# A change to a kernel

A Trainium2 kernel in Tile for eight cores. Each change is traced through the code before it is run; then its result is given, and at the end why.

## The inputs

From the reference program:

~~~python
kernel_name = 'mk_adj_preln_d1_adj_512_03c6d8'
_drawn_inputs = setup_float32
def setup_float32(seed: int = 0):
    np.random.seed(seed)
    _w = jnp.asarray
    def _rec_inputs():
        import jax
        import jax.numpy as jnp
        _gk = jax.random.key(0)
        x = 7.34e-05 + 1 * jax.random.normal(jax.random.fold_in(_gk, 1), (16, 1024, 512), jnp.float32)
        _w = (1.0 + jnp.arange(1024, dtype=jnp.float32)) ** -0.5
        _w = _w / _w.mean()
        _pij = jnp.clip(0.015625 * _w[:, None] * _w[None, :], 0.0, 1.0)
        _a = jax.random.uniform(jax.random.fold_in(_gk, 2), (1024, 1024)) < _pij
        _a = jnp.logical_or(_a, jnp.swapaxes(_a, -1, -2))
        _a = jnp.logical_or(_a, jnp.eye(1024, dtype=bool))
        _af = _a.astype(jnp.float32)
        adj = _af
        return x, adj
    x, adj = _rec_inputs()
    def _L0_gnn_setup():
        import jax, jax.numpy as jnp
        import numpy as np
        B, N, D, H = (16, 1025, 512, 8)
        LN_EPS = 1e-05
        def _make_mask(key, n):
            n_proto = n - 1
            adj = jax.random.bernoulli(key, 0.03, (n_proto, n_proto)).astype(jnp.float32)
            adj = jnp.clip(adj + adj.T + jnp.eye(n_proto, dtype=jnp.float32), 0.0, 1.0)
            mask = jnp.zeros((n, n), dtype=jnp.float32)
            mask = mask.at[0, :].set(1.0).at[:, 0].set(1.0)
            mask = mask.at[1:, 1:].set(adj)
            return mask
        key = jax.random.key(0)
        ks = jax.random.split(key, 7)
        s = 1.0 / np.sqrt(D)
        return {'x': jax.random.normal(ks[0], (B, N, D), dtype=jnp.float32), 'w_qkv': jax.random.uniform(ks[1], (D, 3 * D), dtype=jnp.float32, minval=-s, maxval=s), 'w_proj': jax.random.uniform(ks[2], (D, D), dtype=jnp.float32, minval=-s, maxval=s), 'b_proj': jnp.zeros((D,), dtype=jnp.float32), 'ln_gamma': jnp.ones((D,), dtype=jnp.float32), 'ln_beta': jnp.zeros((D,), dtype=jnp.float32), 'attn_mask': _make_mask(ks[3], N)}
    _L0_gnn_all = _L0_gnn_setup()
    _L0_gnn_in = {k: v for k, v in _L0_gnn_all.items() if k in ('w_qkv', 'w_proj', 'b_proj', 'ln_gamma', 'ln_beta', )}
    del _L0_gnn_all
    return {
        "x": x,
        "adj": adj,
        "L0_gnn_w_qkv": _L0_gnn_in["w_qkv"],
        "L0_gnn_w_proj": _L0_gnn_in["w_proj"],
        "L0_gnn_b_proj": _L0_gnn_in["b_proj"],
        "L0_gnn_ln_gamma": _L0_gnn_in["ln_gamma"],
        "L0_gnn_ln_beta": _L0_gnn_in["ln_beta"],
    }
def setup_float32(seed=0):
    import zlib
    import numpy as np
    out = dict(_drawn_inputs(seed))
    spreads = {'L0_gnn_b_proj': (0.0, 0.1), 'L0_gnn_ln_gamma': (1.0, 0.2), 'L0_gnn_ln_beta': (0.0, 0.1)}
    factors = {}
    for name, (base, spread) in spreads.items():
        noise = np.random.default_rng([zlib.crc32(name.encode()), seed]).standard_normal(out[name].shape)
        drawn = base * np.exp(spread * noise) if base else spread * noise
        out[name] = jnp.asarray(drawn.astype(out[name].dtype))
    for name, factor in factors.items():
        out[name] = (out[name] * factor).astype(out[name].dtype)
    return out
def setup_inputs():
    return {k: jnp.asarray(v).astype(jnp.bfloat16) for k, v in setup_float32(0).items()}
~~~

## The kernel

This version passes the check below. Parts that the changes do not touch are left out, as marked.

~~~python
from contextlib import ExitStack
import concourse.bass as bass
import concourse.tile as tile
from concourse import mybir
from concourse.kernels.custom_comms.mesh import tile_mesh_allgather_device
from concourse.libnrt import ArmIdentity
from concourse.replica_groups import get_dma_mask_from_physical
BF = mybir.dt.bfloat16
F32 = mybir.dt.float32
I32 = mybir.dt.int32
U8 = mybir.dt.uint8
ALU = mybir.AluOpType
ACTF = mybir.ActivationFunctionType
ET = mybir.EngineType
P = 128
N = 1024
D = 512
H = 8
NB = 2
EPS = 1e-5
PREFIX = "L0_gnn_"
CHUNKS = [(0, 0, 512), (0, 512, 512), (1, 0, 256), (1, 256, 256), (1, 512, 128), (1, 640, 128), (1, 768, 128), (1, 896, 128)]
LAT = 150
QLEAD = -8
VLEAD = -1
GS = 1
EARLY = 0
WARM = 11
LNT = 0
PK0 = 2
PKL = 2
PST = 4
PST2 = 2
POOL_MT = (0, 1, 2, 3)
ORDER = (0, 4, 1, 5, 2, 6, 3, 7)
BUFS = dict(T=3, r=2, P=22, E=6, z=3, o=4, z2=3, osb4=2, osb2=2, osb1=4, ot=3)
def input_shard_spec():
    cores = ("core_a", "core_b", "hbm")
    return {"x": (cores, None, None), "adj": (None, cores)}
class Buf:
    def __init__(self, tag, make):
        self.tag, self.make, self.users, self.t = tag, make, [], None
class Task:
    def __init__(self, key, opts, emit, deps=(), allocs=(), uses=(), score=False):
        self.key, self.opts, self.emit, self.score = key, opts, emit, score
        self.allocs = list(allocs)
        self.deps = [d for d in deps if d is not None]
        for b in uses:
            b.users.append(self)
        self.end = self.start = self.eng = None
        self.lag = 0
def plan(tasks, bufs, pre):
# ... lines 53 to 55 left out
    order, ready, outs, left = [], [], {}, {}
# ... lines 57 to 68 left out
    t = 0
    def slot(tag, ahead=0):
        r = ring.setdefault(tag, [])
        i = len(r) + ahead - bufs.get(tag, 1)
# ... lines 73 to 82 left out
    def ready_at(k):
        m = k.base
        for b in k.allocs:
            a = slot(b.tag)
            if a is None:
                return None
            m = max(m, a + LAT)
        return m
    while ready:
        progress = True
        while progress:
# ... lines 94 to 102 left out
            for k in cands:
# ... lines 104 to 107 left out
                if e == "PE":
                    if k.score and not scoring:
# ... lines 110 to 115 left out
                        others = any(c is not k and not c.score and c.opts[0][0] == "PE" for c in cands)
                        if nxt is None and (others or free["ACT"] > t + 300):
                            continue
                    if not k.score and scoring and any(c.score for c in cands):
# ... lines 120 to 131 left out
                order.append(k)
                ready.remove(k)
                for c in outs.get(id(k), ()):
                    own = len(c.opts) == 1 and e == c.opts[0][0]
                    c.base = max(c.base, k.end + k.lag + (0 if k.score and c.score else 60 if own else LAT))
                    left[id(c)] -= 1
                    if not left[id(c)]:
                        ready.append(c)
                progress = True
        nxt = [f for f in free.values() if f > t]
        for k in ready:
            a = ready_at(k)
            if a is not None and a > t:
                nxt.append(a)
        if not nxt:
            if len(order) < len(tasks):
                raise RuntimeError("plan stuck")
            break
        t = min(nxt)
    return order
def careful(tc, ins, out):
# ... lines 153 to 156 left out
    with ExitStack() as es:
        const = es.enter_context(tc.sbuf_pool(name="f_const", bufs=1))
        work = es.enter_context(tc.sbuf_pool(name="f_work", bufs=2))
        dram = es.enter_context(tc.tile_pool(name="f_dram", bufs=1, space=bass.MemoryType.DRAM))
        ps_s = es.enter_context(tc.psum_pool(name="f_ps_s", bufs=2))
        ps_r = es.enter_context(tc.psum_pool(name="f_ps_r", bufs=1))
        mine = dram.tile([NB * N, D], BF, name="f_mine", addr_space="Local")
        every = dram.tile([8, NB * N, D], BF, name="f_every", addr_space="Local")
        adj_mine = dram.tile([N, P], BF, name="f_adj_mine", addr_space="Local")
        adj_all = dram.tile([8, N, P], BF, name="f_adj_all", addr_space="Local")
        nc.sync.dma_start(out=adj_mine[:], in_=adj[:, :])
        tile_mesh_allgather_device(tc, adj_all[:], adj_mine[:], replica_groups=[list(range(8))])
        ident = const.tile([P, P], BF, name="f_ident")
        nc.gpsimd.memset(ident[:], 1.0)
        nc.gpsimd.affine_select(out=ident[:], in_=ident[:], compare_op=ALU.is_equal, fill=0.0, base=0,
                                pattern=[[-1, P]], channel_multiplier=1)
        mhalf = const.tile([P, 1], F32, name="f_mhalf")
        nc.gpsimd.memset(mhalf[:], -0.5)
        wqkv = const.tile([P, 4, 3 * D], BF, name="f_wqkv")
        nc.sync.dma_start(out=wqkv[:], in_=w_qkv[:, :].rearrange("(k p) e -> p k e", p=P))
        wp = const.tile([P, 4, D], BF, name="f_wp")
        nc.sync.dma_start(out=wp[:], in_=w_proj[:, :].rearrange("(k p) e -> p k e", p=P))
        bb, gb, be = (const.tile([P, D], BF, name=f"f_vec{i}") for i in range(3))
        for t, v in zip((bb, gb, be), vin):
            nc.sync.dma_start(out=t[:], in_=v[None, :].to_broadcast([P, D]))
        def normalise(dst, src):
            st = work.tile([P, 6], F32, name="f_st", tag="f_st")
            mv = work.tile([P, 2], F32, name="f_mv", tag="f_mv")
            rs = work.tile([P, 1], F32, name="f_rs", tag="f_rs")
            nc.vector.bn_stats(out=st[:], in_=src)
            nc.vector.bn_aggr(out=mv[:], in_=st[:])
            nc.gpsimd.tensor_scalar(out=rs[:], in0=mv[:, 1:2], scalar1=EPS, scalar2=None, op0=ALU.add)
            nc.gpsimd.tensor_tensor(out=rs[:], in0=rs[:], in1=mhalf[:], op=ALU.pow)
            nc.vector.tensor_scalar(out=dst, in0=src, scalar1=mv[:, 0:1], scalar2=rs[:], op0=ALU.subtract, op1=ALU.mult)
        def flip(dst, src, n):
            for k in range(0, n, 4):
                pt = ps_r.tile([P, 4, P], BF, name="f_pt", tag="f_pt")
                for j in range(4):
                    nc.tensor.transpose(pt[:, j, :], src[:, (k + j) * P:(k + j + 1) * P], ident[:])
                nc.scalar.copy(out=dst[:, k:k + 4, :], in_=pt[:])
        for b in range(NB):
            hT = const.tile([P, 4, N], BF, name="f_hT", tag="f_hT")
            qT = const.tile([64, H, N], BF, name="f_qT", tag="f_qT")
            kT = const.tile([64, H, N], BF, name="f_kT", tag="f_kT")
            vt = const.tile([P, 8, D], BF, name="f_vt", tag="f_vt")
            for t in range(8):
                xt = work.tile([P, D], BF, name="f_x", tag="f_x")
                nc.sync.dma_start(out=xt[:], in_=x[b, t * P:(t + 1) * P, :])
                z = work.tile([P, D], BF, name="f_z", tag="f_z")
# ... lines 206 to 208 left out
            for h in range(H):
                for i, dst in ((0, qT), (1, kT)):
                    for half in range(2):
                        ps = ps_r.tile([P, 512], F32, name="f_psq", tag="f_ps")
                        c = i * D + h * 64
                        for k in range(4):
                            nc.tensor.matmul(ps[0:64, :], lhsT=wqkv[:, k, c:c + 64], rhs=hT[:, k, half * 512:half * 512 + 512],
                                             start=(k == 0), stop=(k == 3))
                        nc.vector.tensor_copy(out=dst[:, h, half * 512:half * 512 + 512], in_=ps[0:64, :])
            for t in range(8):
                ps = ps_r.tile([P, 512], F32, name="f_psv", tag="f_ps")
# ... lines 220 to 223 left out
            for t in range(8):
                ar = work.tile([P, N], BF, name="f_adj", tag="f_adj")
                nc.sync.dma_start(out=ar[:].rearrange("p (r c) -> p r c", r=8), in_=adj_all[:, t * P:(t + 1) * P, :].rearrange("r p c -> p r c"))
                drop = work.tile([P, N], F32, name="f_drop", tag="f_drop")
                nc.vector.tensor_scalar(out=drop[:], in0=ar[:], scalar1=0.0, scalar2=-3e38, op0=ALU.is_equal, op1=ALU.mult)
                osb = work.tile([P, D], BF, name="f_osb", tag="f_osb")
                for h in range(H):
                    S = ps_s.tile([P, N], F32, name="f_S", tag="f_S")
# ... lines 232 to 234 left out
                    sm = work.tile([P, N], F32, name="f_sm", tag="f_sm")
                    nc.vector.tensor_tensor(out=sm[:], in0=S[:], in1=drop[:], op=ALU.add)
                    mx = work.tile([P, 1], F32, name="f_mx", tag="f_mx")
                    nc.vector.tensor_reduce(out=mx[:], in_=sm[:], axis=mybir.AxisListType.X, op=ALU.max)
                    nc.vector.tensor_scalar(out=mx[:], in0=mx[:], scalar1=-0.125, scalar2=None, op0=ALU.mult)
                    pr = work.tile([P, N], BF, name="f_pr", tag="f_pr")
                    tot = work.tile([P, 1], F32, name="f_tot", tag="f_tot")
                    nc.scalar.activation(out=pr[:], in_=sm[:], func=ACTF.Exp, scale=0.125, bias=mx[:], accum_out=tot[:])
                    nc.vector.reciprocal(out=tot[:], in_=tot[:])
                    prT = work.tile([P, 8, P], BF, name="f_prT", tag="f_prT")
                    flip(prT, pr, 8)
                    po = ps_r.tile([P, 512], F32, name="f_po", tag="f_ps")
# ... lines 247 to 251 left out
                ot = work.tile([P, 4, P], BF, name="f_ot", tag="f_ot")
                flip(ot, osb, 4)
                ps = ps_r.tile([P, 512], F32, name="f_psp", tag="f_ps")
                for k in range(4):
                    nc.tensor.matmul(ps[:], lhsT=ot[:, k, :], rhs=wp[:, k, :], start=(k == 0), stop=(k == 3))
                o = work.tile([P, D], BF, name="f_o", tag="f_o")
                nc.vector.tensor_tensor(out=o[:], in0=ps[:], in1=bb[:], op=ALU.add)
                z = work.tile([P, D], BF, name="f_z2", tag="f_z")
                normalise(z[:], o[:])
                xt = work.tile([P, D], BF, name="f_x2", tag="f_x")
# ... lines 262 to 266 left out
                nc.sync.dma_start(out=mine[b * N + t * P:b * N + (t + 1) * P, :], in_=z[:])
        tile_mesh_allgather_device(tc, every[:], mine[:], replica_groups=[list(range(8))])
        for r in range(8):
            for b in range(NB):
                nc.sync.dma_start(out=out[2 * r + b, :, :], in_=every[r, b * N:(b + 1) * N, :])
def kernel(tc, ins, outs):
# ... lines 273 to 276 left out
    out = outs[0]
    place = {}
    for k in range(512):
        a = ArmIdentity(k, n=512)
        place[(k // 128, a.logical)] = a.pa
    def route(k, arm, rank):
        base = arm.logical - arm.logical % 8
        src, dst = place[(k // 128, base + rank)], place[(k // 128, base)]
        return dst, get_dma_mask_from_physical(src.phys, dst.phys)
    outer = ExitStack()
    keep = outer.enter_context(tc.sbuf_pool(name="keep", bufs=1))
    with ExitStack() as es:
        const = es.enter_context(tc.sbuf_pool(name="const", bufs=1))
        work = es.enter_context(tc.sbuf_pool(name="work", bufs=2))
        small = es.enter_context(tc.sbuf_pool(name="small", bufs=6))
        dram = es.enter_context(tc.tile_pool(name="dram", bufs=1, space=bass.MemoryType.DRAM))
        ps_s = es.enter_context(tc.psum_pool(name="ps_s", bufs=BUFS["T"]))
        ps_r = es.enter_context(tc.psum_pool(name="ps_r", bufs=BUFS["r"]))
        pieces = [(ci, j, min(nn, 256)) for ci, (_, _, nn) in enumerate(CHUNKS) for j in range(0, nn, 256)]
        land = [dram.tile([8, rows, D], BF, name=f"land{i}", addr_space="Local") for i, (_, _, rows) in enumerate(pieces)]
        flags = keep.tile([P, 8, 1], F32, name="flags")
        verdict = keep.tile([P, 1], I32, name="verdict")
        maskT = [const.tile([P, 8, 512], I32, name=f"maskT{g}") for g in range(2)]
        maskb = const.tile([P, 8, 512], U8, name="maskb")
        cc = es.enter_context(
            tc.collective(replica_groups=[list(range(8))], shared_outs=[z[:] for z in land] + [flags[:]] + [maskb[:], maskT[1][:]],
                          sems=len(pieces) + 3)
        )
        es.enter_context(tc.manual_schedule(engines={ET.PE, ET.Activation, ET.DVE, ET.Pool, ET.SP}))
        engs = {"PE": nc.tensor, "ACT": nc.scalar, "DVE": nc.vector, "POOL": nc.gpsimd, "SP": nc.sync}
        tasks = []
        def task(*a, **k):
            t = Task(*a, **k)
            tasks.append(t)
            return t
        def wbuf(tag, shape, dt=BF):
            return Buf(tag, lambda: work.tile(shape, dt, name=tag, tag=tag, bufs=BUFS[tag]))
        def rbuf(shape, dt=F32):
            return Buf("r", lambda: ps_r.tile(shape, dt, name="r", tag="r"))
        def cbuf(tag, shape):
            return Buf(tag, lambda: const.tile(shape, BF, name=tag, tag=tag))
        def arrival(ns):
            k = Task(0, [], None)
            k.end = ns
            return k
        ident = const.tile([P, P], BF, name="ident")
        nc.gpsimd.memset(ident[:], 1.0)
        nc.gpsimd.affine_select(
            out=ident[:], in_=ident[:], compare_op=ALU.is_equal, fill=0.0, base=0,
            pattern=[[-1, P]], channel_multiplier=1,
        )
        pid = nc.gpsimd.partition_id()
        kinds = const.tile([P, 8, 2], F32, name="kinds")
        keepv = const.tile([P, 2], F32, name="keepv")
        for r in range(8):
            nc.gpsimd.memset(kinds[:, r, 0:1], 1.0 if r in POOL_MT else -1.0)
            nc.gpsimd.memset(kinds[:, r, 1:2], -1.0 if r in POOL_MT else 1.0)
        nc.gpsimd.tensor_copy(out=keepv[:], in_=kinds[:, bass.ds(pid, 1), :].rearrange("p a b -> p (a b)"))
        idle = work.tile([P, 512], BF, name="idle", tag="z2", bufs=BUFS["z2"])
        nc.vector.memset(idle[:], 0.0)
        warm = ps_s.tile([P, 512], F32, name="T", tag="T")
        for _ in range(WARM):
            nc.tensor.matmul(warm[:], lhsT=idle[:, 0:P], rhs=idle[:], start=True, stop=True)
        mhalf = const.tile([P, 4], F32, name="mhalf")
        nc.gpsimd.memset(mhalf[:], -0.5)
        xs, xin = [[], []], [[], []]
        def load_x(b, q, eng, ns):
            t = const.tile([P, 2, D], BF, name=f"x{b}_{q}")
            eng.dma_start(out=t[:], in_=x[b, 256 * q:256 * q + 256, :].rearrange("(t p) d -> p t d", p=P))
            xs[b] += [t[:, 0, :], t[:, 1, :]]
            a = arrival(ns)
            xin[b] += [a, a]
        wq, win = {}, {}
        def load_w(i, h, eng, ns):
            t = const.tile([P, 4, 256], BF, name=f"w{i}{h}")
            eng.dma_start(out=t[:], in_=w_qkv[:, i * D + h * 256:i * D + h * 256 + 256].rearrange("(k p) e -> p k e", p=P))
            for c in range(2):
                wq[(i, 2 * h + c)] = t[:, :, c * P:(c + 1) * P]
                win[(i, 2 * h + c)] = arrival(ns)
        wp = const.tile([P, 4, D], BF, name="wp")
# ... lines 357 to 377 left out
        for nm, v in (("bb", b_proj), ("gb", gamma), ("be", beta)):
            t = const.tile([P, D], BF, name=nm)
# ... lines 380 to 387 left out
        wpin = arrival(20000)
        units, stream = [], []
        turns = [(ci, p) for ci in range(len(CHUNKS)) for p in range(4)]
        for ci, p in turns:
            b, n0, nn = CHUNKS[ci]
            g = 512 // nn
            last = ci == len(CHUNKS) - 1
            mts = (0, 1, 4, 5, 2, 3, 6, 7) if last else {1: ORDER, 2: (0, 1, 4, 5, 2, 3, 6, 7), 4: tuple(range(8))}[g]
            u = dict(ci=ci, b=b, n0=n0, nn=nn, p=p, P={}, first=len(stream))
            stream += [(u, list(mts[i:i + g])) for i in range(0, 8, g)]
            u["last"] = len(stream) - 1
            units.append(u)
        def need(b, p, half):
            return min(u["first"] for u in units if u["b"] == b and u["p"] == p and (u["n0"] >= 512) == (half == 1))
        hT = [Buf("hT0", lambda: const.tile([P, 4, N], BF, name="hT0", tag="hT0")), cbuf("hT1", [P, 4, N])]
        vt = [const.tile([P, 8, H, 65], BF, name=f"v{b}") for b in range(NB)]
        for b in range(NB):
            nc.gpsimd.memset(vt[b][:, :, :, 64:65], 1.0)
        def rstd(dst, var, n):
            ve = small.tile([P, n], F32, name="ve", tag=f"ve{n}")
            nc.gpsimd.tensor_scalar(out=ve[:], in0=var, scalar1=EPS, scalar2=None, op0=ALU.add)
            nc.gpsimd.tensor_tensor(out=dst, in0=ve[:], in1=mhalf[:, 0:n], op=ALU.pow)
        def copy(e, dst, src):
            if e == "ACT":
                nc.scalar.copy(out=dst, in_=src)
            else:
                nc.vector.tensor_copy(out=dst, in_=src)
        hin = {}
        lnst = {}
        ACT_STATS = ((0, 2),)
        EV = -1000
        def ln(b, t, key):
            q = (b, t // 2)
            if q in ACT_STATS:
                if t % 2 == 0:
                    return
                def sums(e):
                    lnst[q] = [const.tile([P, 2], F32, name=f"{nm}{b}_{t}") for nm in ("sm", "nm", "sq", "rs")]
                    for i in range(2):
                        nc.scalar.activation(out=wp[:, 0, :], in_=xs[b][t - 1 + i], func=ACTF.Copy, accum_out=lnst[q][0][:, i:i + 1])
                def mean(e):
                    nc.gpsimd.tensor_scalar(out=lnst[q][1][:], in0=lnst[q][0][:], scalar1=-1.0 / D, scalar2=None, op0=ALU.mult)
                def squares(e):
                    for i in range(2):
                        nc.scalar.activation(out=wp[:, 0, :], in_=xs[b][t - 1 + i], func=ACTF.Square,
                                             bias=lnst[q][1][:, i:i + 1], accum_out=lnst[q][2][:, i:i + 1])
                    while late_loads:
                        late_loads.pop(0)()
                def rs_(e):
                    ve = small.tile([P, 2], F32, name="ve", tag="ve2")
                    nc.gpsimd.tensor_scalar(out=ve[:], in0=lnst[q][2][:], scalar1=1.0 / D, scalar2=EPS, op0=ALU.mult, op1=ALU.add)
                    nc.gpsimd.tensor_tensor(out=lnst[q][3][:], in0=ve[:], in1=mhalf[:, 0:2], op=ALU.pow)
                s1 = task(key - 50, [("ACT", 1280)], sums, deps=[xin[b][t]])
                s2 = task(key - 50, [("POOL", 200)], mean, deps=[s1])
                s3 = task(key - 50, [("ACT", 1480)], squares, deps=[s2])
                r = task(key - 50, [("POOL", 950)], rs_, deps=[s3])
            else:
                def stats(e):
                    lnst[q] = (small.tile([P, 2, 6], F32, name="st", tag="st"),
                               small.tile([P, 2, 2], F32, name="mv", tag="mv"),
                               small.tile([P, 2], F32, name="rs", tag="rs"))
                    st, mv, rs = lnst[q]
                    for i in range(2):
                        nc.vector.bn_stats(out=st[:, i, :], in_=xs[b][t - 1 + i])
                    for i in range(2):
                        nc.vector.bn_aggr(out=mv[:, i, :], in_=st[:, i, :])
                if t % 2 == 0:
                    return
                s = task(key, [("DVE", 1400)], stats, deps=[xin[b][t]])
                def rs_(e):
                    rstd(lnst[q][2][:], lnst[q][1][:, :, 1], 2)
                r = task(key - 50, [("POOL", 950)], rs_, deps=[s])
            for tt in (t - 1, t):
                zb, pb = wbuf("z", [P, D]), rbuf([P, 4, P], BF)
                if b == 0 and tt >= LNT:
                    pb = Buf("T", lambda: ps_s.tile([P, 4, P], BF, name="T", tag="T"))
                def app(e, tt=tt, zb=zb):
                    if q in ACT_STATS:
                        nc.vector.tensor_scalar(
                            out=zb.t[:], in0=xs[b][tt], scalar1=lnst[q][1][:, tt % 2:tt % 2 + 1],
                            scalar2=lnst[q][3][:, tt % 2:tt % 2 + 1], op0=ALU.add, op1=ALU.mult)
                        return
                    st, mv, rs = lnst[q]
                    nc.vector.tensor_scalar(
                        out=zb.t[:], in0=xs[b][tt], scalar1=mv[:, tt % 2, 0:1], scalar2=rs[:, tt % 2:tt % 2 + 1],
                        op0=ALU.subtract, op1=ALU.mult)
                def tr(e, zb=zb, pb=pb):
                    for k in range(4):
                        nc.tensor.transpose(pb.t[:, k, :], zb.t[:, k * P:(k + 1) * P], ident[:])
                def ev(e, tt=tt, pb=pb):
                    dst = hT[b].t[:, :, tt * P:(tt + 1) * P]
                    if e == "ACT":
                        nc.scalar.activation(out=dst, in_=pb.t[:], func=ACTF.Relu)
                    else:
                        nc.vector.tensor_scalar(out=dst, in0=pb.t[:], scalar1=0.0, scalar2=None, op0=ALU.max)
                z = task(key - 20, [("DVE", 330)], app, deps=[r], allocs=[zb])
                x_ = task(key, [("PE", 430 if b == 0 else 270)], tr, deps=[z], allocs=[pb], uses=[zb])
                hin[(b, tt)] = task(EV + key, [("ACT", 480), ("DVE", 350)], ev, deps=[x_, hin.get((b, 0))],
                                    allocs=[hT[b]] if tt == 0 else [], uses=[pb])
                def xb(e, tt=tt):
                    engs[e].tensor_tensor(out=xs[b][tt], in0=xs[b][tt], in1=be[:], op=ALU.add)
                hin[("x", b, tt)] = task(need(b, 3, 0) + tt, [("POOL", 1110), ("DVE", 340)], xb, deps=[z, vin])
        d1 = need(1, 0, 0)
        for t in range(8):
# ... lines 492 to 494 left out
        def nz(e):
            nc.vector.tensor_scalar(out=adjl.t[:], in0=adjl.t[:], scalar1=0.0, scalar2=None, op0=ALU.is_equal)
        binary = task(-190, [("DVE", 330)], nz, deps=[adjin], uses=[adjl])
        mrd = []
        pb = rbuf([P, 8, P], BF)
        def mtr(e, pb=pb):
            for j in range(8):
                nc.tensor.transpose(pb.t[:, j, :], adjl.t[:, j, :], ident[:])
        turned = task(-400, [("PE", 540)], mtr, deps=[binary], allocs=[pb], uses=[adjl])
        for g in range(2):
            mb = wbuf("P", [P, 512], I32 if g else U8)
            got = maskT[1] if g else maskb
            def mev(e, g=g, mb=mb, pb=pb):
                src = pb.t[:, :, 64 * g:64 * g + 64]
                dst = mb.t[:].rearrange("p (a j) -> p j a", j=8)
                if g:
                    nc.scalar.activation(out=dst, in_=src, func=ACTF.Identity, scale=keepv[:, 1:2], bias=keepv[:, 0:1])
                else:
                    nc.scalar.activation(out=dst, in_=src, func=ACTF.Copy, scale=-1.0, bias=1.0)
            def mbc(e, g=g, mb=mb, got=got):
                sem = cc.sems[len(pieces) + 1 + g]
                cc.remote_dma_broadcast_einops(got[:], mb.t[:], remote_sem=sem,
                                               repeat="R p f -> S p R f")
                cc.wait_inc(sem, 16, acquire=[got[:]])
            a = task(-240 + g, [("ACT", 660 if g else 480)], mev, deps=[turned], allocs=[mb], uses=[pb])
            a = task(-300 + g, [("POOL", 1000)], mbc, deps=[a, vin if g else None], uses=[mb])
            a.lag = 13000 if g else 5000
            mrd.append(a)
        mrd = {1: [mrd[1]] * 8, 0: [mrd[0]] * 8}
        for mt in range(8):
            def wid(e, mt=mt):
                one = 1.0 if mt in POOL_MT else -1.0
                if e == "ACT":
                    nc.scalar.activation(out=maskT[0][:, mt, :], in_=maskb[:, mt, :], func=ACTF.Copy, scale=one)
                else:
                    engs[e].tensor_scalar(out=maskT[0][:, mt, :], in0=maskb[:, mt, :], scalar1=one, scalar2=None, op0=ALU.mult)
            mrd[0][mt] = task(ORDER.index(mt) - 2, [("DVE", 600), ("ACT", 480)], wid, deps=[mrd[0][mt]])
        qk, qkb = {}, {}
        for b in range(NB):
            for p in range(4):
                for which, half in ((1, 0), (0, 0), (1, 1), (0, 1)):
# ... lines 536 to 538 left out
                    def mm(e, b=b, p=p, which=which, half=half, pb=pb):
                        for k in range(4):
                            nc.tensor.matmul(pb.t[:], lhsT=wq[(which, p)][:, k, :],
                                             rhs=hT[b].t[:, k, half * 512:half * 512 + 512], start=(k == 0), stop=(k == 3))
                    def ev(e, pb=pb, ob=ob):
                        copy(e, ob.t[:], pb.t[:])
                    if (b, half) == (0, 0) and p < EARLY:
                        pb.tag, pb.make = "T", lambda: ps_s.tile([P, 512], F32, name="T", tag="T")
                        a = None
                        for c in range(2):
                            def part(e, c=c, p=p, which=which, pb=pb):
                                for k in range(4):
                                    nc.tensor.matmul(pb.t[:, c * 256:c * 256 + 256], lhsT=wq[(which, p)][:, k, :],
                                                     rhs=hT[0].t[:, k, c * 256:c * 256 + 256], start=(k == 0), stop=(k == 3))
                            a = task(key - 50, [("PE", 640)], part, deps=[win[(which, p)], a] + [hin[(0, 2 * c + i)] for i in range(2)],
                                     allocs=[] if c else [pb], uses=[hT[0]])
                    else:
                        a = task(key, [("PE", 1060)], mm, deps=[win[(which, p)]] + [hin[(b, 4 * half + i)] for i in range(4)],
                                 allocs=[pb], uses=[hT[b]])
                    qk[(b, p, which, half)] = task(EV + key, [("DVE", 620), ("ACT", 480)], ev, deps=[a], allocs=[ob], uses=[pb])
                    qkb[(b, p, which, half)] = ob
        vrd = {}
        for b in range(NB):
            for p in range(4):
                for g in range(2):
                    pb = rbuf([P, 4, P])
                    key = need(b, p, 0) + VLEAD + 2 * g
                    def mm(e, b=b, p=p, g=g, pb=pb):
                        for i in range(4):
                            for k in range(4):
                                nc.tensor.matmul(pb.t[:, i, :], lhsT=hT[b].t[:, k, (4 * g + i) * P:(4 * g + i + 1) * P],
                                                 rhs=wq[(2, p)][:, k, :], start=(k == 0), stop=(k == 3))
                    def ev(e, b=b, p=p, g=g, pb=pb):
                        copy(e, vt[b][:, 4 * g:4 * g + 4, 2 * p:2 * p + 2, 0:64],
                             pb.t[:].rearrange("p m (h d) -> p m h d", h=2))
                    a = task(key, [("PE", 1060)], mm, deps=[win[(2, p)]] + [hin[(b, 4 * g + i)] for i in range(4)],
                             allocs=[pb], uses=[hT[b]])
                    vrd[(b, p, g)] = task(EV + key, [("DVE", 620), ("ACT", 480)], ev, deps=[a], uses=[pb])
        prev = None
        for s, (u, mts) in enumerate(stream):
            b, n0, nn, p, ci = u["b"], u["n0"], u["nn"], u["p"], u["ci"]
            g, qh = len(mts), n0 // 512
            T = Buf("T", lambda: ps_s.tile([P, 2, 512], F32, name="T", tag="T"))
            E, Pt = wbuf("E", [P, 512, 2]), wbuf("P", [P, 512, 2])
            khs = sorted({mt // 4 for mt in mts})
            def sc(e, b=b, p=p, n0=n0, nn=nn, qh=qh, mts=mts, T=T):
                qb = qkb[(b, p, 0, qh)].t
                for i, mt in enumerate(mts):
                    kb = qkb[(b, p, 1, mt // 4)].t
                    mo = (mt % 4) * P
                    for a in range(2):
                        r = slice(64 * a, 64 * a + 64)
                        nc.tensor.matmul(T.t[:, a, i * nn:(i + 1) * nn], lhsT=kb[r, mo:mo + P],
                                         rhs=qb[r, n0 % 512:n0 % 512 + nn], start=True, stop=True)
            def ex(e, T=T, E=E):
                nc.scalar.activation(out=E.t[:].rearrange("p n a -> p a n"), in_=T.t[:], func=ACTF.Exp, scale=0.125)
            prev = task(s, [("PE", 270)], sc, deps=[prev, qk[(b, p, 0, qh)]] + [qk[(b, p, 1, h)] for h in khs],
                        allocs=[T], uses=[qkb[(b, p, 0, qh)]] + [qkb[(b, p, 1, h)] for h in khs], score=True)
            x_ = task(s, [("ACT", 905)], ex, deps=[prev], allocs=[E], uses=[T])
            runs = []
            for i, mt in enumerate(mts):
                if runs and (mt in POOL_MT) == runs[-1][2]:
                    runs[-1][1] = i + 1
                else:
                    runs.append([i, i + 1, mt in POOL_MT])
            for ri, (i0, i1, pl) in enumerate(runs):
                def mk(e, E=E, Pt=Pt, i0=i0, i1=i1, pl=pl, mts=mts, n0=n0, nn=nn):
                    w = slice(i0 * nn, i1 * nn)
                    o_, i_ = (z.t[:].rearrange("p n a -> p (n a)").bitcast(I32)[:, w] for z in (Pt, E))
                    m = maskT[n0 // 512][:, mts[i0]:mts[i0] + i1 - i0, n0 % 512:n0 % 512 + nn]
                    if i1 - i0 == 1:
                        m = m[:, 0, :]
                    else:
                        o_, i_ = (z.rearrange("p (g n) -> p g n", n=nn) for z in (o_, i_))
                    engs[e].tensor_tensor(out=o_, in0=i_, in1=m, op=ALU.mult if pl else ALU.bitwise_and)
                n = (i1 - i0) * nn
                mtask = task(s - (40 if ci == len(CHUNKS) - 1 else 0), [("POOL", 100 + 2 * n)] if pl else [("DVE", 70 + 1.05 * n)], mk,
                             deps=[x_, u["P"][mts[0]][2] if ri else None] + [mrd[qh][mt] for mt in mts[i0:i1]], allocs=[Pt] if ri == 0 else [], uses=[E])
                for i in range(i0, i1):
                    u["P"][mts[i]] = (Pt, i * nn, mtask)
        recips = const.tile([P, NB, 8, H], F32, name="recips")
        ones = const.tile([P, P], BF, name="ones")
        nc.gpsimd.memset(ones[:], 1.0)
        allnorms = []
        for ci, (b, n0, nn) in enumerate(CHUNKS):
            nt = nn // P
            us = [u for u in units if u["ci"] == ci]
            osb = wbuf(f"osb{nt}", [P, nt, D])
            ysb = osb
            norms = []
            for u in us:
                for hs in ((0, 1),) if nt < 4 else ((0,), (1,)):
                    pb = rbuf([P, 512])
                    nh, h0 = len(hs), 2 * u["p"] + hs[0]
                    key = u["last"] + 2
                    def av(e, u=u, hs=hs, pb=pb, b=b, nt=nt):
                        for t in range(nt):
                            for j, a in enumerate(hs):
                                c = 65 * (t * len(hs) + j)
                                for i, mt in enumerate(ORDER):
                                    Pt, off, _ = u["P"][mt]
                                    nc.tensor.matmul(pb.t[:, c:c + 65],
                                                     lhsT=Pt.t[:, off + t * P:off + (t + 1) * P, a],
                                                     rhs=vt[b][:, mt, 2 * u["p"] + a, :], start=(i == 0), stop=(i == 7))
                    def nm(e, h0=h0, nh=nh, pb=pb, nt=nt, osb=osb, b=b, n0=n0):
                        o4 = pb.t[:, 0:65 * nt * nh].rearrange("p (t h e) -> p t h e", t=nt, h=nh)
                        r = recips[:, b, n0 // P:n0 // P + nt, h0:h0 + nh]
                        nc.vector.reciprocal(out=r, in_=o4[:, :, :, 64])
                        dst = osb.t[:, 0:nt, h0 * 64:(h0 + nh) * 64].rearrange("p t (h e) -> p t h e", h=nh)
                        nc.vector.tensor_tensor(out=dst, in0=o4[:, :, :, 0:64],
                                                in1=r[:, :, :, None].to_broadcast([P, nt, nh, 64]), op=ALU.mult)
                    x_ = task(key, [("PE", 270 * nt * nh)], av,
                              deps=[u["P"][m][2] for m in range(8)] + [vrd[(b, u["p"], g)] for g in range(2)],
                              allocs=[pb], uses=list({id(u["P"][m][0]): u["P"][m][0] for m in range(8)}.values()))
                    norms.append(task(EV + key, [("DVE", 280 + 70 * nt * nh)], nm, deps=[x_] + norms[:1],
                                      allocs=[osb] if not norms else [], uses=[pb]))
            allnorms += norms
            ys = []
            for t in range(nt):
                pb, ot, pc, ob, z2 = rbuf([P, 4, P], BF), wbuf("ot", [P, 4, P]), rbuf([P, 512]), wbuf("o", [P, D]), wbuf("z2", [P, D])
                key = us[-1]["last"] + (2 + PST * t if nn == 512 else (PK0 if ci < 4 else PKL) + PST2 * t)
                sm = {}
                def pa(e, t=t, pb=pb, osb=osb):
                    for k in range(4):
                        nc.tensor.transpose(pb.t[:, k, :], osb.t[:, t, k * P:(k + 1) * P], ident[:])
                def pae(e, pb=pb, ot=ot):
                    copy(e, ot.t[:], pb.t[:])
                def pp(e, ot=ot, pc=pc):
                    for k in range(4):
                        nc.tensor.matmul(pc.t[:], lhsT=ot.t[:, k, :], rhs=wp[:, k, :], start=(k == 0), stop=(k == 3))
                def po(e, pc=pc, ob=ob):
                    nc.vector.tensor_tensor(out=ob.t[:], in0=pc.t[:], in1=bb[:], op=ALU.add)
                def st(e, ob=ob, sm=sm):
                    sm["st"] = small.tile([P, 6], F32, name="st2", tag="st2")
                    sm["mv"] = small.tile([P, 2], F32, name="mv2", tag="mv2")
                    sm["rs"] = small.tile([P, 1], F32, name="rs2", tag="rs2")
                    nc.vector.bn_stats(out=sm["st"][:], in_=ob.t[:])
                    nc.vector.bn_aggr(out=sm["mv"][:], in_=sm["st"][:])
                def rs(e, sm=sm):
                    rstd(sm["rs"][:], sm["mv"][:, 1:2], 1)
                    sm["nm"] = small.tile([P, 1], F32, name="nm2", tag="nm2")
                    nc.gpsimd.tensor_scalar(out=sm["nm"][:], in0=sm["mv"][:, 0:1], scalar1=sm["rs"][:], scalar2=-1.0,
                                            op0=ALU.mult, op1=ALU.mult)
                def zz(e, ob=ob, z2=z2, sm=sm):
                    if e == "ACT":
                        nc.scalar.activation(out=z2.t[:], in_=ob.t[:], func=ACTF.Identity, scale=sm["rs"][:], bias=sm["nm"][:])
                    else:
                        nc.vector.tensor_scalar(out=z2.t[:], in0=ob.t[:], scalar1=sm["rs"][:], scalar2=sm["nm"][:],
                                                op0=ALU.mult, op1=ALU.add)
                def zg(e, z2=z2):
                    nc.vector.tensor_tensor(out=z2.t[:], in0=z2.t[:], in1=gb[:], op=ALU.mult)
                def ox(e, ob=ob, b=b, i=n0 // P + t):
                    engs[e].tensor_tensor(out=ob.t[:], in0=ob.t[:], in1=xs[b][i], op=ALU.add)
                def yy(e, t=t, ob=ob, z2=z2, ysb=ysb):
                    engs[e].tensor_tensor(out=ysb.t[:, t, :], in0=z2.t[:], in1=ob.t[:], op=ALU.add)
                if ci == len(CHUNKS) - 1:
                    X = Buf("T", lambda: ps_s.tile([P, 4, P], BF, name="T", tag="T"))
                    Y = Buf("T", lambda: ps_s.tile([P, 512], F32, name="T", tag="T"))
                    w = None
                    for k0, k1 in ((0, 3), (3, 4)):
                        def pa2(e, k0=k0, k1=k1):
                            for k in range(k0, k1):
                                nc.tensor.transpose(X.t[:, k, :], osb.t[:, 0, k * P:(k + 1) * P], ident[:])
                        def pae2(e, k0=k0, k1=k1):
                            copy(e, ot.t[:, k0:k1, :], X.t[:, k0:k1, :])
                        def pp2(e, k0=k0, k1=k1):
                            if k0 == 0:
                                nc.tensor.matmul(Y.t[:], lhsT=ident[:], rhs=bb[:], start=True, stop=False)
                            for k in range(k0, k1):
                                nc.tensor.matmul(Y.t[:], lhsT=ot.t[:, k, :], rhs=wp[:, k, :], start=False, stop=(k == 3))
                        b1 = task(key, [("PE", 70 * (k1 - k0))], pa2, deps=norms[k0:k1] + [prev, w],
                                  allocs=[] if k0 else [X], uses=[osb])
                        b2 = task(EV + key, [("DVE", 80 + 70 * (k1 - k0)), ("ACT", 170 + 80 * (k1 - k0))][::-1 if k0 == 0 else 1], pae2, deps=[b1],
                                  allocs=[] if k0 else [ot], uses=[X])
                        w = task(key, [("PE", 270 * (k1 - k0) + (0 if k0 else 270))], pp2, deps=[b2, wpin, vin, w],
                                 allocs=[] if k0 else [Y], uses=[ot])
                    def st2(e):
                        sm["st"] = small.tile([P, 6], F32, name="st2", tag="st2")
                        sm["mv"] = small.tile([P, 2], F32, name="mv2", tag="mv2")
                        sm["rs"] = small.tile([P, 1], F32, name="rs2", tag="rs2")
                        nc.vector.bn_stats(out=sm["st"][:], in_=Y.t[:])
                        nc.vector.bn_aggr(out=sm["mv"][:], in_=sm["st"][:])
                    def zz2(e):
                        nc.vector.tensor_scalar(out=z2.t[:], in0=Y.t[:], scalar1=sm["mv"][:, 0:1], scalar2=sm["rs"][:],
                                                op0=ALU.subtract, op1=ALU.mult)
                    def ox2(e, b=b, i=n0 // P):
                        nc.vector.tensor_tensor(out=ob.t[:], in0=Y.t[:], in1=xs[b][i], op=ALU.add)
                    def rs2(e):
                        rstd(sm["rs"][:], sm["mv"][:, 1:2], 1)
                    b3 = task(key, [("DVE", 820)], st2, deps=[w], uses=[Y])
                    b4 = task(key - 500, [("POOL", 800)], rs2, deps=[b3])
                    b5 = task(key, [("DVE", 600)], ox2, deps=[b3, hin[("x", b, n0 // P)]], allocs=[ob], uses=[Y])
                    b6 = task(key, [("DVE", 600)], zz2, deps=[b4, b5], allocs=[z2], uses=[Y])
                    b7 = task(key, [("DVE", 340)], zg, deps=[b6], uses=[z2])
                    ys.append(task(key, [("DVE", 340)], yy, deps=[b7], uses=[ob, z2]))
                    continue
                a1 = task(key, [("PE", 270)], pa, deps=norms, allocs=[pb], uses=[osb])
                a2 = task(EV + key, [("DVE", 350), ("ACT", 480)], pae, deps=[a1], allocs=[ot], uses=[pb])
                a3 = task(key, [("PE", 1060)], pp, deps=[a2, wpin], allocs=[pc], uses=[ot])
                a4 = task(EV + key, [("DVE", 620)], po, deps=[a3, vin], allocs=[ob], uses=[pc])
                a5 = task(key, [("DVE", 820)], st, deps=[a4], uses=[ob])
                a6 = task(key - 500, [("POOL", 1050)], rs, deps=[a5])
                a7 = task(key, [("DVE", 330), ("ACT", 480)], zz, deps=[a6], allocs=[z2], uses=[ob])
                a8 = task(key, [("DVE", 340)], zg, deps=[a7], uses=[z2])
                a9 = task(key, [("DVE", 340), ("POOL", 1110)][:1 if ci > 2 else 2], ox, deps=[a7, hin[("x", b, n0 // P + t)]], uses=[ob])
                ys.append(task(key, [("DVE", 340), ("POOL", 1110)][:1 if ci > 2 else 2], yy, deps=[a8, a9], uses=[ob, z2]))
            for pi, (pc_, j0, rows) in enumerate(pieces):
                if pc_ != ci:
                    continue
                r0, t0, tn = n0 + j0, j0 // P, rows // P
                def ship(e, pi=pi, b=b, r0=r0, rows=rows, t0=t0, tn=tn, ysb=ysb):
                    y = ysb.t[:, t0:t0 + tn, :]
                    ld = land[pi]
                    slot = cc.sems[pi]
                    own = out[b, r0:r0 + rows, :].rearrange("(t p) d -> p t d", p=P)
                    others = out.rearrange("(r b) n d -> b r n d", b=2)[b, 1:8, r0:r0 + rows, :].rearrange("r (a n) d -> a r (n d)", a=16)
                    src = ld[1:8].rearrange("r (a n) d -> a r (n d)", a=16)
                    for k, arm in enumerate(tc.SwitchCoreId([ET.Pool, ET.SP], n=512)):
                        rank = arm.logical % 8
                        if rank:
                            pa, m = route(k, arm, rank)
                            cc.remote_dma(
                                ld[rank].rearrange("(t p) d -> p t d", p=P), y,
                                remote_sem=slot, pid=pa.pnc, routing_id=pa.rid, dma_engine_mask=m)
                        else:
                            cc.wait_entry_barrier(synchronizes=[ld[:]])
                            inc = sum(route(k, arm, r)[1].bit_count() for r in range(1, 8))
                            cc.wait_inc(slot, inc, acquire=[ld[:]])
                            nc.sync.dma_start(out=own, in_=y)
                            nc.sync.dma_start(out=others, in_=src)
                sh = task(us[-1]["last"] + (6 if t0 + tn == nt else 2), [("POOL", 900)], ship, deps=ys[t0:t0 + tn] + ([sh] if pi else []))
                ysb.users.append(sh)
        okt = const.tile([P, 1], BF, name="okt")
        okf = const.tile([P, 1], F32, name="okf")
        fb_ = rbuf([P, 1])
        def ck1(e):
            flat = recips[:].rearrange("p b t h -> p (b t h)")
            lo = const.tile([P, NB * 8 * H], BF, name="lo")
            nc.vector.tensor_scalar(out=lo[:], in0=flat, scalar1=1e-20, scalar2=None, op0=ALU.is_ge)
            nc.vector.scalar_tensor_tensor(out=lo[:], in0=flat, scalar=1e20, in1=lo[:], op0=ALU.is_le, op1=ALU.mult)
            nc.vector.tensor_reduce(out=okt[:], in_=lo[:], axis=mybir.AxisListType.X, op=ALU.min)
        def ck2(e):
            nc.tensor.matmul(fb_.t[:], lhsT=ones[:], rhs=okt[:], start=True, stop=True)
        def ck3(e):
            nc.vector.tensor_scalar(out=okf[:], in0=fb_.t[:], scalar1=float(P), scalar2=None, op0=ALU.is_ge)
        def ck4(e):
            cc.remote_dma_broadcast_einops(flags[:], okf[:], remote_sem=cc.sems[len(pieces)],
                                           repeat="R p f -> S p R f")
            cc.wait_inc(cc.sems[len(pieces)], 16, acquire=[flags[:]])
        def ck5(e):
            nc.vector.tensor_reduce(out=verdict[:], in_=flags[:].rearrange("p r f -> p (r f)"),
                                    axis=mybir.AxisListType.X, op=ALU.min)
        LATE = len(stream)
        c1 = task(LATE + 3, [("DVE", 900)], ck1, deps=allnorms + ys)
        c2 = task(LATE + 3, [("PE", 200)], ck2, deps=[c1], allocs=[fb_])
        c3 = task(EV, [("DVE", 150)], ck3, deps=[c2], uses=[fb_])
        c4 = task(LATE, [("POOL", 1000)], ck4, deps=[c3, sh])
        task(10 * LATE, [("DVE", 150)], ck5, deps=[c4] + ys)
        order = plan(tasks, BUFS, pre)
        for k in order:
# ... lines 799 to 806 left out
~~~

## The check

Each version is built for the chip and then run in the instruction-level simulator with its race detector on. The run must end, and the outputs must be finite and agree with the reference within bounds. A version can fail by a data race, a semaphore race, a deadlock, NaN or inf, wrong values, a read of memory that it has not written, or a refusal by the build. The simulator fills memory that was never written with NaN and refuses most reads of bytes that still belong to an earlier tile. Tile gives a tile its slot at its first write; tiles of one tag take their slots in the order in which the code first writes them, while other ready work may be reordered; a deadlock over slots is found when the kernel is built. The race detector takes semaphore waits and drains, with what follows from them, as order. Queue order serves between TensorE's matmuls and transposes, except in the row-tile case below; on another engine it does not order a compute instruction's write after an earlier compute instruction's read, whatever the distance. It also counts as data races, when nothing orders them, two engines on one PSUM bank and 32-partition quadrant, reads included; two matmuls from different row tiles of one tiling mode into one bank and quadrant; and two Pool instructions in which different Q7 cores both read or both write the same 16 partitions, the cores being counted from each operand's start partition. A wait on an engine's compute instruction covers its earlier compute instructions. Most reads of SBUF or PSUM bytes last written under another tensor's name are refused, padding included.

## Change 1, to the kernel above

~~~diff
--- before.py
+++ after.py
@@ -298,9 +298,10 @@
         verdict = keep.tile([P, 1], I32, name="verdict")
         maskT = [const.tile([P, 8, 512], I32, name=f"maskT{g}") for g in range(2)]
         maskb = const.tile([P, 8, 512], U8, name="maskb")
+        clear = const.tile([P, 8, 1], F32, name="clear")
         cc = es.enter_context(
-            tc.collective(replica_groups=[list(range(8))], shared_outs=[z[:] for z in land] + [flags[:]] + [maskb[:], maskT[1][:]],
-                          sems=len(pieces) + 3)
+            tc.collective(replica_groups=[list(range(8))], shared_outs=[z[:] for z in land] + [flags[:]] + [maskb[:], maskT[1][:], maskT[0][:], clear[:]],
+                          sems=len(pieces) + 4)
         )
         es.enter_context(tc.manual_schedule(engines={ET.PE, ET.Activation, ET.DVE, ET.Pool, ET.SP}))
         engs = {"PE": nc.tensor, "ACT": nc.scalar, "DVE": nc.vector, "POOL": nc.gpsimd, "SP": nc.sync}
@@ -616,6 +617,21 @@
                              deps=[x_, u["P"][mts[0]][2] if ri else None] + [mrd[qh][mt] for mt in mts[i0:i1]], allocs=[Pt] if ri == 0 else [], uses=[E])
                 for i in range(i0, i1):
                     u["P"][mts[i]] = (Pt, i * nn, mtask)
+        done = const.tile([P, 1], F32, name="done")
+        ready = const.tile([P, 1], F32, name="ready")
+        def hs1(e):
+            nc.vector.memset(done[:], 1.0)
+        def hs2(e):
+            nc.gpsimd.tensor_copy(out=ready[:], in_=done[:])
+            sem = cc.sems[len(pieces) + 3]
+            cc.remote_dma_broadcast_einops(clear[:], ready[:], remote_sem=sem, repeat="R p f -> S p R f")
+            cc.wait_inc(sem, 16, acquire=[clear[:]])
+        def hs3(e):
+            nc.gpsimd.tensor_copy(out=done[:], in_=clear[:, 0, :])
+        cleared = task(0, [("DVE", 100)], hs1, deps=list({id(m): m for u in units if u["n0"] < 512 for _, _, m in u["P"].values()}.values()))
+        cleared = task(0, [("POOL", 1000)], hs2, deps=[cleared])
+        cleared.lag = 5000
+        cleared = task(0, [("POOL", 150)], hs3, deps=[cleared])
         recips = const.tile([P, NB, 8, H], F32, name="recips")
         ones = const.tile([P, P], BF, name="ones")
         nc.gpsimd.memset(ones[:], 1.0)
@@ -746,27 +762,33 @@
                 if pc_ != ci:
                     continue
                 r0, t0, tn = n0 + j0, j0 // P, rows // P
-                def ship(e, pi=pi, b=b, r0=r0, rows=rows, t0=t0, tn=tn, ysb=ysb):
+                spot = pi - len(pieces) + 2
+                def ship(e, spot=spot, pi=pi, b=b, r0=r0, rows=rows, t0=t0, tn=tn, ysb=ysb):
                     y = ysb.t[:, t0:t0 + tn, :]
-                    ld = land[pi]
                     slot = cc.sems[pi]
                     own = out[b, r0:r0 + rows, :].rearrange("(t p) d -> p t d", p=P)
-                    others = out.rearrange("(r b) n d -> b r n d", b=2)[b, 1:8, r0:r0 + rows, :].rearrange("r (a n) d -> a r (n d)", a=16)
-                    src = ld[1:8].rearrange("r (a n) d -> a r (n d)", a=16)
+                    if spot >= 0:
+                        ld = maskT[0][:]
+                        cells = ld.bitcast(BF)[:, :, 512 * spot:512 * spot + 512]
+                        others = out.rearrange("(r b) n d -> b n r d", b=2)[b, r0:r0 + P, 1:8, :]
+                        src, y2 = cells[:, 1:8, :], ysb.t[:, 0, :]
+                    else:
+                        ld, y2 = land[pi][:], y
+                        others = out.rearrange("(r b) n d -> b r n d", b=2)[b, 1:8, r0:r0 + rows, :].rearrange("r (a n) d -> a r (n d)", a=16)
+                        src = land[pi][1:8].rearrange("r (a n) d -> a r (n d)", a=16)
                     for k, arm in enumerate(tc.SwitchCoreId([ET.Pool, ET.SP], n=512)):
                         rank = arm.logical % 8
                         if rank:
                             pa, m = route(k, arm, rank)
-                            cc.remote_dma(
-                                ld[rank].rearrange("(t p) d -> p t d", p=P), y,
-                                remote_sem=slot, pid=pa.pnc, routing_id=pa.rid, dma_engine_mask=m)
+                            dst = cells[:, rank, :] if spot >= 0 else land[pi][rank].rearrange("(t p) d -> p t d", p=P)
+                            cc.remote_dma(dst, y2, remote_sem=slot, pid=pa.pnc, routing_id=pa.rid, dma_engine_mask=m)
                         else:
-                            cc.wait_entry_barrier(synchronizes=[ld[:]])
+                            cc.wait_entry_barrier(synchronizes=[ld])
                             inc = sum(route(k, arm, r)[1].bit_count() for r in range(1, 8))
-                            cc.wait_inc(slot, inc, acquire=[ld[:]])
+                            cc.wait_inc(slot, inc, acquire=[ld])
                             nc.sync.dma_start(out=own, in_=y)
                             nc.sync.dma_start(out=others, in_=src)
-                sh = task(us[-1]["last"] + (6 if t0 + tn == nt else 2), [("POOL", 900)], ship, deps=ys[t0:t0 + tn] + ([sh] if pi else []))
+                sh = task(us[-1]["last"] + (6 if t0 + tn == nt else 2), [("POOL", 900)], ship, deps=ys[t0:t0 + tn] + ([sh] if pi else []) + ([cleared] if spot >= 0 else []))
                 ysb.users.append(sh)
         okt = const.tile([P, 1], BF, name="okt")
         okf = const.tile([P, 1], F32, name="okf")
~~~

### Trace

1. Hunks in order.
- Hunk 1 adds `clear` ([P, 8, 1] F32, const), puts `maskT[0][:]` and `clear[:]` in `shared_outs`, and raises `sems` to `len(pieces) + 4`.
- Hunk 2 adds `done` and `ready` ([P, 1] F32) and the chain `hs1` (DVE), `hs2` (POOL), `hs3` (POOL), with semaphore index `len(pieces) + 3`.
- Hunk 3 sends the last pieces into `maskT[0]` seen as BF instead of `land[pi]`, rewrites `src`, `others` and the destination, and makes those ships depend on `cleared`.

2. Pieces and `spot`. CHUNKS gives 2 pieces for chunk 0 (512 rows by 256), one each for chunks 2 and 3 (256 rows), and one each for the four 128-row chunks. Chunk 1 decides the count: its entry is `(0, 512, 512)`, so it also gives 2. That makes 2+2+1+1+4 = 10. `spot = pi - 10 + 2`: pi 0 gives -8, pi 7 gives -1, pi 8 gives 0, pi 9 gives 1. Pieces 8 and 9 are `(1, 768, 128)` and `(1, 896, 128)`, rows = 128. `spot` is bound as a default argument, so each closure keeps its own value.

3. Semaphores. Ships use indices 0..9, the verdict flags 10, the mask broadcasts 11 and 12, the handshake 13. `sems` is 14, so index 13 exists and has no other user. The slots of pieces 8 and 9 keep their single waiter and the same `inc`, a sum of `bit_count()` over the route masks; the masks passed to `remote_dma` are the same `m`.

4. Shapes. `maskT[0]` is [128, 8, 512] I32, so `ld.bitcast(BF)` is [128, 8, 1024]. Spot 0 takes columns 0:512, spot 1 takes 512:1024: disjoint bytes within each row of 4 KiB halves of 1 KiB each... corrected: a rank's row is 2 KiB, and each spot takes 1 KiB of it. `cells[:, rank, :]` is [128, 512]; `y2 = ysb.t[:, 0, :]` is [128, 512], and nt is 1 there. `src` is [128, 7, 512]; `others` is `out` viewed as b n r d, indexed `[b, r0:r0 + P, 1:8, :]`, also [128, 7, 512]. For rank 3, partition p, the cell holds row r0+p of that core's batch b, and it goes to out[2*3+b, r0+p]. Values agree. Row 0 of the cells is never read, and `own` still covers rank 0. For spot < 0, the rewritten branch yields the old `src`, destination and `others`; `y2` equals `y`.

5. Are the partitions legal? The SBUF-side patterns take partitions from dim 0 and step the rest inside the row, which is what the Trainium skill's DMA page asks for. Last dims are contiguous, 1 KiB runs. No cast occurs: `ysb`, the cells and `out` are all BF.

6. Who uses `maskT[0]` otherwise? `wid` writes it on DVE or ACT; `mk` reads `maskT[n0 // 512]`, so only chunks with n0 < 512: chunks 0, 2 and 3 (n0 0, 0, 256). Chunk 1 has n0 512, and chunks 4..7 start at 512, 640, 768, 896; all read `maskT[1]`. The list in `hs1`'s deps filters `u["n0"] < 512` and gathers every mask task of those units, Pool and DVE alike, deduplicated by id. No reader is missed. Every element of `u["P"]` is filled by then, because the stream loop precedes this code.

7. Question: can a remote write reach core 0's `maskT[0]` while core 0 still reads it? On core 0 the chain is as follows. `nc.vector.memset(done[:], 1.0)` sits after the DVE masks in DVE's queue, though it waits on no Pool mask, because `done` shares no bytes with them. `nc.gpsimd.tensor_copy(out=ready[:], in_=done[:])` waits on the memset, which covers the earlier DVE instructions. This copy sits after the Pool masks in Pool's queue. The broadcast reads `ready`, so it waits for the copy's completion, and a wait on an engine's compute instruction covers its earlier compute instructions: the Pool masks too. Queue order alone would not suffice for a write after a read, but the links from the memset to the copy and from the copy to the broadcast are tracked data dependences, and a wait on each engine's later instruction covers its earlier masks. So core 0's flag leaves only after both engines' reads are done.

8. On the sender, `cc.wait_inc(sem, 16, acquire=[clear[:]])` guards `clear`, and `hs3`, `nc.gpsimd.tensor_copy(out=done[:], in_=clear[:, 0, :])`, reads column 0, core 0's flag. The 16 matches the flags broadcast of the same form, which has the same [P, 8, 1] shape; it is a full count from all senders, not an intermediate one. Pool therefore passes `hs3` only after core 0's flag landed. The ship depends on `cleared`, so it is emitted behind `hs3`, and its remote DMA is issued behind that wait, provided `remote_dma` issues from Pool, as the ships' "POOL" option and the Pool arm indicate. The order is then core 0 reads, flag, wait, remote write. The ACT copies in `wid` are covered because the masks that read them waited for them.

9. Does `hs3` overwrite `done` too early? Its earlier reader is the `ready` copy on Pool. The broadcast reads `ready`, not `done`, and `hs3` waits for `clear`, which needs this core's own broadcast too. The write after read is tracked besides.

10. Landing side on core 0. `cc.wait_inc(slot, inc, acquire=[ld])` precedes `nc.sync.dma_start(out=others, in_=src)`, and the count covers seven senders. Spot 1's remote writes may land while spot 0's store reads: bytes 0..1023 against 1024..2047 of each 2 KiB row, disjoint. The acquire names all of `maskT[0]` twice; it adds at most waiting by the second piece for the first store. No bytes come from another tensor's name: rows 1..7 are written as `maskT[0]` by the senders.

11. Deadlock? `hs1` needs masks up to chunk 3, `hs2` follows, and `hs3` blocks Pool until the flags arrive. Every core runs the same order and sends before it waits, so the wait has a sender ahead of it on each core. Nothing needed for the chunk 0..3 masks comes after `hs3`, since their tasks are its predecessors. The ordering lines inside `plan` are partly left out; the printed part adds a task only once `left[id(c)]` runs out, and `hs1` cannot precede its masks.

12. Legality of new operands. Memset and copies are on [P, 1] F32 in SBUF; Pool touches no PSUM. `hs3` and the `ready` copy use all 128 partitions from 0, so each Q7 core stays on its own 16. Growth is three tiny tiles; the space sum is skipped. `land[8]` and `land[9]` stay declared and are not written; they sit in `shared_outs` and nothing reads them.

13. Fallback: `maskT[0]` lives in a pool that closes before any later code, and core 0 has awaited all its incoming pieces. Other cores receive nothing into it.

14. Weighing: no fault follows from the printed lines. The riskiest access is the remote write of `cells[:, rank, :]` into core 0's `maskT[0]`, closed by the chain from `hs1` through `cc.wait_inc(sem, 16, acquire=[clear[:]])` to `hs3`. What remains open is the builder's treatment of a locally written shared output. A pass is expected.

Verdict before the run: it passes the check (chance of passing: 75 in 100).

### Result

The version passed the check.

## Why change 1 passed

A near version failed with a data race:

~~~text
concourse.bass_interp.WorkerRaceCondition: Worker process crashed during simulation: 1 (exit code 1)
Worker 1 raised bass_rust.RaceCondition: Multi-core race on maskT0_126: prior op issued by core 0, current op issued by core 2 (detected on core 0)
WRITE(maskT0_126) without proper synchronization with prior op READ(maskT0_126) which is core 0 Pool instruction #140, but this WRITE is only synchronized with core 0 Pool instructions through #139.
[cut]
~~~

From that version to this one:

~~~diff
--- before.py
+++ after.py
@@ -619,13 +619,14 @@
                     u["P"][mts[i]] = (Pt, i * nn, mtask)
         done = const.tile([P, 1], F32, name="done")
-        seen = const.tile([P, 1], F32, name="seen")
+        ready = const.tile([P, 1], F32, name="ready")
         def hs1(e):
             nc.vector.memset(done[:], 1.0)
         def hs2(e):
+            nc.gpsimd.tensor_copy(out=ready[:], in_=done[:])
             sem = cc.sems[len(pieces) + 3]
-            cc.remote_dma_broadcast_einops(clear[:], done[:], remote_sem=sem, repeat="R p f -> S p R f")
+            cc.remote_dma_broadcast_einops(clear[:], ready[:], remote_sem=sem, repeat="R p f -> S p R f")
             cc.wait_inc(sem, 16, acquire=[clear[:]])
         def hs3(e):
-            nc.gpsimd.tensor_copy(out=seen[:], in_=clear[:, 0, :])
+            nc.gpsimd.tensor_copy(out=done[:], in_=clear[:, 0, :])
         cleared = task(0, [("DVE", 100)], hs1, deps=list({id(m): m for u in units if u["n0"] < 512 for _, _, m in u["P"].values()}.values()))
         cleared = task(0, [("POOL", 1000)], hs2, deps=[cleared])
~~~

The weakest place is the remote write into core 0's `maskT[0]` while core 0's Pool masks may still read it. In the near version the broadcast read `done` straight after the DVE memset, so core 0's flag could leave with nothing covering a late Pool mask. The message shows this: the write from core 2 was "only synchronized with core 0 Pool instructions through #139", while the prior read is "Pool instruction #140", a Pool mask, since Pool reads `maskT[0]` nowhere else.

The passing version adds `nc.gpsimd.tensor_copy(out=ready[:], in_=done[:])` and broadcasts `ready`. That copy is a Pool instruction emitted after the Pool masks, since `hs1` depends on them in the plan; waiting for it covers Pool's earlier instructions, the rule the check states.

On the sending side `cc.wait_inc` executes nothing by default. What holds a sender is `hs3`, which reads `clear[:, 0, :]`, the buffer in `acquire=`. Its output also changed, from `seen` to `done`, and `done` is read by no send. The two ships that write `maskT[0]` follow `hs3` in order on Pool. The near run does not separate the two edits; its message names Pool coverage on core 0, which the new copy supplies.

On a chip. No chip run of this version is shown, and a pass in the simulator leaves that open.

The trace in hindsight. The forecast was right, and step 7 decided it: the `ready` copy on Pool covers the Pool masks. The near run confirms that nothing else covered all of them.

Step 8 holds: `wait_inc` runs nothing itself, but the read of `clear` in `hs3` waits for the count, and that holds Pool. Step 11 is right that `hs3` blocks Pool and that each core sends before it waits. One clause of it is false: of "the chunk 0..3 masks", those of chunk 1 (n0 512) are dropped by the filter and are not predecessors of `hs3`. Nothing turns on that, because the handshake needs only the masks of chunks 0, 2 and 3.

Step 4 corrected its own slip, "4 KiB halves of 1 KiB each": a rank's row is 2 KiB.

Step 8 guessed that `remote_dma` issues from Pool, and step 11 leaned on `plan`, partly left out. The result settles the closing doubt about a locally written shared output.

To carry over. When a buffer is reused as a remote landing place, check that the flag freeing it is sent from data produced after the last reader on every engine that reads it, not just on one of them.
